# A change to a kernel

A Trainium2 kernel in Tile for eight cores. Each change is traced through the code before it is run; then its result is given, and at the end why.

## The reference

~~~python
import numpy as np
import jax
import jax.numpy as jnp
def _softmax(x, axis=-1):
    return jax.nn.softmax(x, axis=axis)
def _gelu(x):
    return jax.nn.gelu(x, approximate=True)
def _silu(x):
    return jax.nn.silu(x)
def _sigmoid(x):
    return jax.nn.sigmoid(x)
def _layernorm(x, axis=-1, eps=1e-05):
    m = jnp.mean(x, axis=axis, keepdims=True)
    v = jnp.var(x, axis=axis, keepdims=True)
    return (x - m) / jnp.sqrt(v + eps)
def _scatter_add(tgt, idx, src, axis=0):
    return tgt.at[idx].add(src)
def _segment_sum(src, seg, n):
    return jax.ops.segment_sum(src, seg, n)
kernel_name = 'mk_adj_resnorm_d2_adj_r2_a623fd'
def setup_float32(seed: int=0):
    np.random.seed(seed)
    _w = jnp.asarray
    def _rec_inputs():
        import jax
        import jax.numpy as jnp
        _gk = jax.random.key(0)
        x = -0.000929 + 1 * jax.random.normal(jax.random.fold_in(_gk, 1), (8192, 64), jnp.float32)
        _a = jax.random.bernoulli(jax.random.fold_in(_gk, 2), 0.000488281, (8192, 8192))
        _a = jnp.logical_or(_a, jnp.swapaxes(_a, -1, -2))
        _a = jnp.logical_or(_a, jnp.eye(8192, dtype=bool))
        _af = _a.astype(jnp.float32)
        adj = _af
        return (x, adj)
    x, adj = _rec_inputs()
    def _L0_gnn_setup():
        import jax, jax.numpy as jnp
        import numpy as np
        N, D_IN, D_OUT = (8192, 64, 64)
        AVG_DEG = 32.0
        L2_EPS = 1e-12
        key = jax.random.key(0)
        kx, ka, kw, kb = jax.random.split(key, 4)
        X = jax.random.normal(kx, (N, D_IN), dtype=jnp.float32)
        adj = (jax.random.uniform(ka, (N, N)) < AVG_DEG / N).astype(jnp.float32)
        bound = 1.0 / np.sqrt(2 * D_IN)
        W = jax.random.uniform(kw, (2 * D_IN, D_OUT), dtype=jnp.float32, minval=-bound, maxval=bound)
        b = jax.random.uniform(kb, (D_OUT,), dtype=jnp.float32, minval=-bound, maxval=bound)
        return {'X': X, 'adj': adj, 'W': W, 'b': b}
    _L0_gnn_all = _L0_gnn_setup()
    _L0_gnn_in = {k: v for k, v in _L0_gnn_all.items() if k in ('W', 'b')}
    del _L0_gnn_all
    def _L1_gnn_setup():
        import jax, jax.numpy as jnp
        import numpy as np
        N = 8192
        F = 64
        O = 64
        key = jax.random.key(0)
        k1, k2, k3 = jax.random.split(key, 3)
        features = jax.random.normal(k1, (N, F), dtype=jnp.float32)
        adj = jax.random.uniform(k2, (N, N), dtype=jnp.float32)
        W = jax.random.normal(k3, (O, 2 * F), dtype=jnp.float32)
        return {'features': features, 'adj': adj, 'W': W}
    _L1_gnn_all = _L1_gnn_setup()
    _L1_gnn_in = {k: v for k, v in _L1_gnn_all.items() if k in ('W',)}
    del _L1_gnn_all
    return {'x': x, 'adj': adj, 'L0_gnn_W': _L0_gnn_in['W'], 'L0_gnn_b': _L0_gnn_in['b'], 'L1_gnn_W': _L1_gnn_in['W']}
def reference_float32(x, adj, L0_gnn_W, L0_gnn_b, L1_gnn_W):
    import jax
    import jax.numpy as jnp
    def _L0_gnn_ref(X, adj, W, b):
        import jax, jax.numpy as jnp
        import numpy as np
        N, D_IN, D_OUT = (8192, 64, 64)
        AVG_DEG = 32.0
        L2_EPS = 1e-12
        deg = jnp.clip(jnp.sum(adj, axis=1, keepdims=True) + 1.0, 1.0, None)
        h_neigh = (adj @ X + X) / deg
        concat = jnp.concatenate([X, h_neigh], axis=1)
        z = concat @ W + b
        out = jax.nn.relu(z)
        norm = jnp.linalg.norm(out, axis=1, keepdims=True)
        return out / jnp.maximum(norm, L2_EPS)
    def _L1_gnn_ref(features, adj, W):
        import jax, jax.numpy as jnp
        import numpy as np
        N = 8192
        F = 64
        O = 64
        deg = jnp.sum(adj, axis=1, keepdims=True)
        neigh = adj @ features / (deg + 1.0)
        data = jnp.concatenate([features, neigh], axis=-1)
        return data @ W.T
    x = _layernorm(x + _L0_gnn_ref(x, adj, L0_gnn_W, L0_gnn_b), axis=-1)
    x = _layernorm(x + _L1_gnn_ref(x, adj, L1_gnn_W), axis=-1)
    return x
_drawn_inputs = setup_float32
def setup_float32(seed=0):
    import zlib
    import numpy as np
    out = dict(_drawn_inputs(seed))
    spreads = {}
    factors = {'L0_gnn_b': 2.874}
    for name, (base, spread) in spreads.items():
        noise = np.random.default_rng([zlib.crc32(name.encode()), seed]).standard_normal(out[name].shape)
        drawn = base * np.exp(spread * noise) if base else spread * noise
        out[name] = jnp.asarray(drawn.astype(out[name].dtype))
    for name, factor in factors.items():
        out[name] = (out[name] * factor).astype(out[name].dtype)
    return out
def setup_inputs():
    return {k: jnp.asarray(v).astype(jnp.bfloat16) for k, v in setup_float32(0).items()}
def reference(**inputs):
    out = reference_float32(**{k: v.astype(jnp.float32) for k, v in inputs.items()})
    return jax.tree.map(lambda v: v.astype(jnp.bfloat16), out)
~~~

## The kernel

This version passes the check below.

~~~python
from concourse import mybir, masks
import concourse.bass as bass
from concourse.libnrt import PhysicalAddress, get_dma_mask_from_physical, logical_to_physical_core_id
def input_shard_spec():
    return {"adj": (("core_a", "core_b", "hbm"), None), "x": (("core_a", "core_b", "hbm"), None)}
def kernel(tc, ins, outs):
    nc = tc.nc
    bf, f32 = mybir.dt.bfloat16, mybir.dt.float32
    OP = mybir.AluOpType
    AF = mybir.ActivationFunctionType
    x, adj, W0, b0, W1 = (ins[k] for k in ("x", "adj", "L0_gnn_W", "L0_gnn_b", "L1_gnn_W"))
    out = outs[0]
    GROUPS = [list(range(8))]
    NB = 32
    adj_v = adj[:, :].rearrange("(g i rb) (a c) -> rb g a i c", g=4, i=32, rb=8, a=4)
    x_v = x[:, :].rearrange("(p r) f -> p (r f)", p=128)
    out_v = out[:, :].rearrange("(c p r) f -> p c (r f)", c=8, p=128)
    ENG = {mybir.EngineType.DVE, mybir.EngineType.PE, mybir.EngineType.Activation, mybir.EngineType.Pool, mybir.EngineType.SP}
    with (
        tc.tile_pool(name="const", bufs=1) as cp,
        tc.tile_pool(name="ld", bufs=4) as lp,
        tc.tile_pool(name="adjT", bufs=1) as ap_,
        tc.tile_pool(name="work", bufs=3) as wp,
        tc.tile_pool(name="pset", bufs=1, space=bass.MemoryType.PSUM) as pset,
        tc.tile_pool(name="pacc", bufs=2, space=bass.MemoryType.PSUM) as pacc,
        tc.tile_pool(name="pm", bufs=2, space=bass.MemoryType.PSUM) as pm,
    ):
        xo = cp.tile([128, 8, 64], bf, name="xo")
        w0s = cp.tile([64, 2, 64], bf, name="w0s")
        w1r = cp.tile([64, 128], bf, name="w1r")
        bias = cp.tile([128, 64], bf, name="bias")
        nc.sync.dma_start(out=xo[:].rearrange("p t f -> p (t f)"), in_=x_v)
        nc.scalar.dma_start(out=w0s[:], in_=W0[:, :].rearrange("(t k) n -> k t n", t=2))
        eps = cp.tile([128, 1], f32, name="eps")
        warm = cp.tile([128, 1], f32, name="warm")
        nc.vector.memset(eps[:], 1e-5)
        nc.scalar.activation(out=warm[:], in_=eps[:], func=AF.Sqrt)
        yall = [cp.tile([128, 8, 64], bf, name=f"ya{k}") for k in range(8)]
        xw = cp.tile([128, 8, 8, 65], bf, name="xw")
        og = [cp.tile([128, 8, 256], bf, name=f"og{h}") for h in range(2)]
        xwo = cp.tile([128, 8, 65], bf, name="xwo")
        z0 = cp.tile([128, 8, 64], f32, name="z0")
        d2 = cp.tile([128, 8], f32, name="d2")
        e2 = cp.tile([128, 8], f32, name="e2")
        identb = cp.tile([128, 128], bf, name="identb")
        identf = cp.tile([128, 128], f32, name="identf")
        zero = cp.tile([128, 128], bf, name="zero")
        w1c = cp.tile([64, 2, 64], f32, name="w1c")
        ob = [cp.tile([128, 4, 64], bf, name=f"ob{h}") for h in range(2)]
        ms_cm = tc.manual_schedule(engines=ENG)
        ms_cm.__enter__()
        masks.make_identity(nc, identb[:])
        masks.make_identity(nc, identf[:])
        cc_cm = tc.collective(replica_groups=GROUPS, shared_outs=[y[:] for y in yall] + [xw[:], og[0][:], og[1][:]], sems=11)
        cc = cc_cm.__enter__()
        nc.gpsimd.memset(xwo[:, :, 64:65], 1.0)
        nc.vector.memset(zero[:], 0.0)
        xto_p = pset.tile([64, 8, 128], bf, name="xto_p", tag="s0")
        xto = cp.tile([64, 8, 128], bf, name="xto")
        for k in range(8):
            nc.tensor.transpose(out=xto_p[:, k, :], in_=xo[:, k, :], identity=identb[:])
        nc.scalar.copy(out=xto[:, 0:4, :], in_=xto_p[:, 0:4, :])
        nc.vector.tensor_copy(out=xto[:, 4:8, :], in_=xto_p[:, 4:8, :])
        zo_p = [pset.tile([128, 8, 64], f32, name=f"zo_p{t}", tag=f"s{1 + t}") for t in range(2)]
        for t in range(2):
            for k in range(8):
                nc.tensor.matmul(out=zo_p[t][:, k, :], lhsT=xto[:, k, :], rhs=w0s[:, 1 - t, :], start=True, stop=True)
        nc.scalar.copy(out=xwo[:, 0:4, 0:64], in_=zo_p[0][:, 0:4, :])
        nc.vector.tensor_copy(out=xwo[:, 4:8, 0:64], in_=zo_p[0][:, 4:8, :])
        inc = cc.remote_dma_broadcast_einops(
            xw[:].rearrange("p e k f -> p (e k f)"), xwo[:].rearrange("p k f -> p (k f)"), remote_sem=cc.sems[8],
            repeat="R (m e) f -> S (R m) (e f)", sizes={"e": 8},
        )
        cc.wait_inc(cc.sems[8], inc, acquire=[xw[:]])
        nc.scalar.dma_start(out=bias[:], in_=b0[None, :].to_broadcast([128, 64]))
        nc.scalar.dma_start(out=w1r[:], in_=W1[:, :])
        def setup2():
            nc.vector.tensor_tensor(
                out=z0[:], in0=zo_p[1][:], in1=bias[:].unsqueeze(1).to_broadcast([128, 8, 64]), op=OP.add
            )
            wcen = cp.tile([64, 2, 64], f32, name="wcen")
            st, mv = cp.tile([64, 2, 6], f32, name="wst"), cp.tile([64, 2, 2], f32, name="wmv")
            w1p = pm.tile([64, 2, 64], f32, name="w1p", tag="m")
            nc.vector.tensor_copy(out=wcen[:, 0, :], in_=w1r[:, 64:128])
            nc.vector.tensor_tensor(out=wcen[:, 1, :], in0=w1r[:, 0:64], in1=identf[0:64, 0:64], op=OP.add)
            for t in range(2):
                nc.vector.bn_stats(out=st[:, t, :], in_=wcen[:, t, :])
            for t in range(2):
                nc.vector.bn_aggr(out=mv[:, t, :], in_=st[:, t, :])
            for t in range(2):
                nc.vector.tensor_scalar(out=wcen[:, t, :], in0=wcen[:, t, :], scalar1=mv[:, t, 0:1], scalar2=None, op0=OP.subtract)
            for t in range(2):
                nc.tensor.transpose(out=w1p[:, t, :], in_=wcen[:, t, :], identity=identf[0:64, 0:64])
            nc.scalar.copy(out=w1c[:], in_=w1p[:])
            for j in range(4):
                acc2.append(pset.tile([128, 512], f32, name=f"acc2{j}", tag=f"s{j}"))
                nc.tensor.matmul(out=acc2[j][:, 0:128], lhsT=zero[:], rhs=zero[:], start=True, stop=False, skip_group_check=True)
        acc2 = []
        def a2(rb):
            return acc2[rb // 2][:, 64 * (rb % 2):64 * (rb % 2) + 64]
        adjT = [ap_.tile([128, NB, 128], f32, name=f"aT{k}") for k in range(8)]
        aTb = [
            t[:].rearrange("p t i -> p (t i)").bitcast(bf).rearrange("p (t i two) -> p t i two", t=NB, two=2) for t in adjT
        ]
        st8 = [dict() for _ in range(8)]
        def wt(rb, name, shape, dt=f32):
            st8[rb][name] = wp.tile(shape, dt, name=name)
            return st8[rb][name]
        def load_t(rb, g):
            A = lp.tile([128, 1024], f32, name="A")
            nc.sync.dma_start(out=A[:].bitcast(bf), in_=adj_v[rb, g])
            st8[rb][g] = A
        def tr(rb, g, lo=0, hi=NB):
            nc.vector.transpose(
                out=adjT[rb][:, lo:hi, 32 * g:32 * g + 32],
                in_=st8[rb][g][:].rearrange("p (q b) -> p b q", b=NB)[:, lo:hi, :],
            )
        def l1(rb, lo=0, hi=64):
            if lo == 0:
                st8[rb]["acc"] = pacc.tile([128, 65], f32, name="acc")
                nc.tensor.matmul(out=st8[rb]["acc"][:], lhsT=identb[:], rhs=xwo[:, rb, :], start=True, stop=False)
            acc = st8[rb]["acc"]
            for r in range(lo, hi):
                nc.tensor.matmul(
                    out=acc[:], lhsT=aTb[rb][:, r // 2, :, r % 2], rhs=xw[:, r // 8, r % 8, :], start=False, stop=(r == 63)
                )
        def ln_a(rb, fast):
            acc = st8[rb]["acc"]
            d1, z, zr = wt(rb, "d1", [128, 1]), wt(rb, "z", [128, 64]), wt(rb, "zr", [128, 64])
            sq, ss, rn = wt(rb, "sq", [128, 64]), wt(rb, "ss", [128, 1]), wt(rb, "rn", [128, 1])
            nc.vector.tensor_scalar(out=d1[:], in0=acc[:, 64:65], scalar1=1.0, scalar2=None, op0=OP.max)
            nc.vector.scalar_tensor_tensor(out=z[:], in0=z0[:, rb, :], scalar=d1[:], in1=acc[:, 0:64], op0=OP.mult, op1=OP.add)
            nc.scalar.activation(out=zr[:], in_=z[:], func=AF.Relu)
            if fast:
                nc.vector.scalar_tensor_tensor(out=sq[:], in0=z[:], scalar=0.0, in1=z[:], op0=OP.max, op1=OP.mult, accum_out=ss[:])
            else:
                nc.scalar.activation(out=sq[:], in_=zr[:], func=AF.Square, accum_out=ss[:])
            nc.scalar.activation(out=rn[:], in_=ss[:], func=AF.Sqrt)
            nc.scalar.copy(out=d2[:, rb:rb + 1], in_=acc[:, 64:65])
            nc.gpsimd.tensor_scalar(out=e2[:, rb:rb + 1], in0=d2[:, rb:rb + 1], scalar1=d2[:, rb:rb + 1], scalar2=1e-5, op0=OP.mult, op1=OP.mult)
        def ln_b(rb):
            u, n, e1 = wt(rb, "u", [128, 64]), wt(rb, "n", [128, 1]), wt(rb, "e1", [128, 1])
            s = st8[rb]
            nc.vector.scalar_tensor_tensor(out=n[:], in0=s["d1"][:], scalar=1e-12, in1=s["rn"][:], op0=OP.mult, op1=OP.max)
            nc.vector.tensor_scalar(out=e1[:], in0=n[:], scalar1=n[:], scalar2=1e-5, op0=OP.mult, op1=OP.mult)
            nc.vector.scalar_tensor_tensor(out=u[:], in0=xo[:, rb, :], scalar=n[:], in1=s["zr"][:], op0=OP.mult, op1=OP.add)
        def ln_c(rb):
            s = st8[rb]
            st, rs = wt(rb, "st", [128, 6]), wt(rb, "rs", [128, 1])
            nc.vector.bn_stats(out=st[:], in_=s["u"][:].unsqueeze(2).to_broadcast([128, 64, 2]))
            nc.scalar.activation(out=rs[:], in_=st[:, 2:3], func=AF.Sqrt, scale=1.0 / 64, bias=s["e1"][:])
        def ln_d(rb):
            nc.vector.reciprocal(out=st8[rb]["rs"][:], in_=st8[rb]["rs"][:])
        def pe_t(rb):
            ut_p = pm.tile([64, 128], f32, name="ut_p", tag="m")
            nc.tensor.transpose(out=ut_p[:], in_=st8[rb]["u"][:], identity=identf[:])
            ut = wt(rb, "ut", [64, 128])
            nc.scalar.copy(out=ut[:], in_=ut_p[:])
        def pe_y(rb):
            y_p = pm.tile([128, 64], f32, name="y_p", tag="m")
            nc.tensor.matmul(out=y_p[:], lhsT=st8[rb]["ut"][:], rhs=w1c[:, 0, :], start=True, stop=True)
            ymine = wt(rb, "ymine", [128, 64], bf)
            nc.scalar.activation(out=ymine[:], in_=y_p[:], func=AF.Copy, scale=st8[rb]["rs"][:])
            ya = yall[rb]
            inc = cc.remote_dma_broadcast_einops(
                ya[:].rearrange("p e f -> p (e f)"), ymine[:], remote_sem=cc.sems[rb],
                repeat="R (m e) f -> S (R m) (e f)", sizes={"e": 8},
            )
            cc.wait_inc(cc.sems[rb], inc, acquire=[ya[:]])
        def pe_s0(rb):
            rd = wt(rb, "rd", [128, 1])
            nc.gpsimd.tensor_scalar(out=rd[:], in0=st8[rb]["rs"][:], scalar1=d2[:, rb:rb + 1], scalar2=None, op0=OP.mult)
        def pe_s1(rb):
            s_p = pm.tile([128, 64], f32, name="s_p", tag="m")
            nc.tensor.matmul(out=s_p[:], lhsT=st8[rb]["ut"][:], rhs=w1c[:, 1, :], start=True, stop=True)
            own = wt(rb, "own", [128, 64], bf)
            nc.scalar.activation(out=own[:], in_=s_p[:], func=AF.Copy, scale=st8[rb]["rd"][:])
        def pe_s2(rb):
            nc.tensor.matmul(out=a2(rb), lhsT=identb[:], rhs=st8[rb]["own"][:], start=False, stop=False, skip_group_check=True)
        def l2(k, rb):
            for e in range(8):
                r = 8 * e + k
                nc.tensor.matmul(
                    out=a2(rb), lhsT=aTb[rb][:, r // 2, :, r % 2], rhs=yall[k][:, e, :],
                    start=False, stop=(k == 7 and e == 7), skip_group_check=True,
                )
        for rb in range(8):
            for g in range(4):
                load_t(rb, g)
        pid = nc.sync.partition_id()
        def run(kq):
            for k, q in kq:
                l2(k, q)
        done = set()
        for t in range(8):
            p, pp = t - 1, t - 2
            early, was_early = p >= 3, pp >= 3
            todo = [(k, q) for k in range(pp + 1 if t >= 4 else pp) for q in range(p + 1) if (k, q) not in done]
            if t == 7:
                todo, rest = todo[:9], todo[9:] + [(k, 7) for k in range(6)]
            done.update(todo)
            if t == 1:
                setup2()
            if was_early:
                ln_d(pp)
            tr(t, 0)
            if was_early:
                pe_t(pp)
            if p >= 0:
                l1(p, 0, 20)
            if pp >= 0:
                if not was_early:
                    pe_t(pp)
                    ln_d(pp)
            if p >= 0 and not was_early:
                l1(p, 20, 40)
            if pp >= 0:
                pe_y(pp)
                pe_s0(pp)
            if p >= 0:
                l1(p, 20 if was_early else 40, 64)
            tr(t, 1)
            if pp >= 0:
                pe_s1(pp)
                run(todo[:2])
                pe_s2(pp)
            run(todo[2:])
            if p >= 0 and early:
                ln_a(p, p == 6)
            tr(t, 2)
            if p >= 0:
                if early:
                    ln_b(p)
                else:
                    ln_a(p, False)
            if t < 7:
                if early:
                    ln_c(p)
                tr(t, 3)
                if p >= 0 and not early:
                    ln_b(p)
                    ln_c(p)
        for c in range(4):
            tr(7, 3, 8 * c, 8 * c + 8)
            if c == 0:
                ln_c(6)
                pe_t(6)
            l1(7, 16 * c, 16 * c + 16)
        ln_d(6)
        pe_y(6)
        ln_a(7, True)
        run(rest[:5])
        ln_b(7)
        pe_s0(6)
        pe_t(7)
        ln_c(7)
        ln_d(7)
        run(rest[5:7])
        pe_y(7)
        pe_s0(7)
        pe_s1(6)
        first = rest[7:] + [(6, q) for q in range(8)]
        last = [kq for kq in first if kq[1] >= 4]
        first = [kq for kq in first if kq[1] < 4]
        run(first[:2])
        pe_s2(6)
        run(first[2:])
        pe_s1(7)
        n_early = 6
        run(last[:n_early])
        pe_s2(7)
        run([(7, q) for q in range(4)])
        run(last[n_early:])
        run([(7, q) for q in range(4, 8)])
        n2 = [dict() for _ in range(4)]
        def stat(j):
            s = n2[j]
            s["st"] = cp.tile([128, 2, 3], f32, name=f"st2{j}")
            s["rs"] = cp.tile([128, 2], f32, name=f"rs2{j}")
            s["nb"] = cp.tile([128, 2], f32, name=f"nb2{j}")
            nc.vector.bn_stats(
                out=s["st"][:].rearrange("p h c -> p (h c)"), in_=acc2[j][:, 0:128].rearrange("p (h f) -> p f h", h=2)
            )
            for h in range(2):
                nc.scalar.activation(
                    out=s["rs"][:, h:h + 1], in_=s["st"][:, h, 2:3], func=AF.Sqrt, scale=1.0 / 64,
                    bias=e2[:, 2 * j + h:2 * j + h + 1],
                )
        def norm(j):
            s = n2[j]
            nc.vector.reciprocal(out=s["rs"][:], in_=s["rs"][:])
            if j < 3:
                nc.vector.scalar_tensor_tensor(
                    out=s["nb"][:], in0=s["st"][:, :, 1], scalar=-1.0, in1=s["rs"][:], op0=OP.mult, op1=OP.mult
                )
            for h in range(2):
                o = ob[j // 2][:, 2 * (j % 2) + h, :]
                if h == 0 or j == 3:
                    nc.vector.tensor_scalar(
                        out=o, in0=a2(2 * j + h), scalar1=s["st"][:, h, 1:2], scalar2=s["rs"][:, h:h + 1],
                        op0=OP.subtract, op1=OP.mult,
                    )
                else:
                    nc.scalar.activation(
                        out=o, in_=a2(2 * j + h), func=AF.Identity, scale=s["rs"][:, h:h + 1], bias=s["nb"][:, h:h + 1]
                    )
        def send(h):
            for arm in tc.SwitchCoreId([mybir.EngineType.Pool], n=128):
                rank = arm.logical % 8
                dst = logical_to_physical_core_id(arm.logical - rank)
                to = PhysicalAddress.from_phys(dst)
                mask = get_dma_mask_from_physical(int(arm) % 128, dst)
                cc.remote_dma(
                    og[h][:, rank, :], ob[h][:].rearrange("p a f -> p (a f)"), remote_sem=cc.sems[9 + h],
                    pid=to.pnc, routing_id=to.rid, dma_engine_mask=mask,
                )
                if rank == 0:
                    total = sum(
                        bin(get_dma_mask_from_physical(logical_to_physical_core_id(arm.logical + r), dst)).count("1")
                        for r in range(8)
                    )
                    cc.wait_inc(cc.sems[9 + h], total, acquire=[og[h][:]])
        stat(0)
        stat(1)
        norm(0)
        stat(2)
        norm(1)
        send(0)
        stat(3)
        norm(2)
        norm(3)
        send(1)
        cc_cm.__exit__(None, None, None)
        ms_cm.__exit__(None, None, None)
        with tc.If(pid == 0):
            for h in range(2):
                nc.sync.dma_start(out=out_v[:, :, 256 * h:256 * h + 256], in_=og[h][:])
~~~

## The check

Each version is built for the chip and then run in the instruction-level simulator with its race detector on. The run must end, and the outputs must be finite and agree with the reference within bounds. A version can fail by a data race, a semaphore race, a deadlock, NaN or inf, wrong values, a read of memory that it has not written, or a refusal by the build. The simulator fills memory that was never written with NaN and refuses most reads of bytes that still belong to an earlier tile. Tile gives a tile its slot at its first write; tiles of one tag take their slots in the order in which the code first writes them, while other ready work may be reordered; a deadlock over slots is found when the kernel is built.

## Change 1, to the kernel above

~~~diff
--- before.py
+++ after.py
@@ -12,9 +12,9 @@
     out = outs[0]
     GROUPS = [list(range(8))]
     NB = 32
-    adj_v = adj[:, :].rearrange("(g i rb) (a c) -> rb g a i c", g=4, i=32, rb=8, a=4)
-    x_v = x[:, :].rearrange("(p r) f -> p (r f)", p=128)
-    out_v = out[:, :].rearrange("(c p r) f -> p c (r f)", c=8, p=128)
+    adj_v = adj[:, :].rearrange("(hr gp g i l) (a s h c) -> hr l h gp a i g s c", hr=2, gp=2, g=2, i=32, l=4, a=4, s=2, h=2)
+    x_v = x[:, :].rearrange("(h p l) f -> p h (l f)", h=2, p=128)
+    out_v = out[:, :].rearrange("(c h p l) f -> h p c (l f)", c=8, h=2, p=128)
     ENG = {mybir.EngineType.DVE, mybir.EngineType.PE, mybir.EngineType.Activation, mybir.EngineType.Pool, mybir.EngineType.SP}
     with (
         tc.tile_pool(name="const", bufs=1) as cp,
@@ -29,7 +29,7 @@
         w0s = cp.tile([64, 2, 64], bf, name="w0s")
         w1r = cp.tile([64, 128], bf, name="w1r")
         bias = cp.tile([128, 64], bf, name="bias")
-        nc.sync.dma_start(out=xo[:].rearrange("p t f -> p (t f)"), in_=x_v)
+        nc.sync.dma_start(out=xo[:].rearrange("p (h l) f -> p h (l f)", h=2), in_=x_v)
         nc.scalar.dma_start(out=w0s[:], in_=W0[:, :].rearrange("(t k) n -> k t n", t=2))
         eps = cp.tile([128, 1], f32, name="eps")
         warm = cp.tile([128, 1], f32, name="warm")
@@ -106,24 +106,30 @@
         def wt(rb, name, shape, dt=f32):
             st8[rb][name] = wp.tile(shape, dt, name=name)
             return st8[rb][name]
-        def load_t(rb, g):
-            A = lp.tile([128, 1024], f32, name="A")
-            nc.sync.dma_start(out=A[:].bitcast(bf), in_=adj_v[rb, g])
-            st8[rb][g] = A
-        def tr(rb, g, lo=0, hi=NB):
+        def load_t(rb, j):
+            A = lp.tile([128, 2, 2, 256], f32, name="A")
+            for g in range(2):
+                for c in range(2):
+                    nc.sync.dma_start(out=A[:, g, c].bitcast(bf), in_=adj_v[rb // 4, rb % 4, j // 2, j % 2][:, :, g, c])
+            st8[rb][j] = A
+        def tr(rb, j, lo=0, hi=16):
+            h, gp = divmod(j, 2)
             nc.vector.transpose(
-                out=adjT[rb][:, lo:hi, 32 * g:32 * g + 32],
-                in_=st8[rb][g][:].rearrange("p (q b) -> p b q", b=NB)[:, lo:hi, :],
+                out=adjT[rb][:, 16 * h + lo:16 * h + hi, 64 * gp:64 * gp + 64].rearrange("p t (g i) -> p t g i", g=2),
+                in_=st8[rb][j][:].rearrange("p g s (m t) -> p t g (s m)", t=16)[:, lo:hi],
             )
-        def l1(rb, lo=0, hi=64):
-            if lo == 0:
+        def cols(rb, k, e):
+            return aTb[rb][:, 16 * (k // 4) + 2 * e + k % 4 // 2, :, k % 2]
+        def l1(rb, h, lo=0, hi=8):
+            if (h, lo) == (0, 0):
                 st8[rb]["acc"] = pacc.tile([128, 65], f32, name="acc")
                 nc.tensor.matmul(out=st8[rb]["acc"][:], lhsT=identb[:], rhs=xwo[:, rb, :], start=True, stop=False)
             acc = st8[rb]["acc"]
-            for r in range(lo, hi):
-                nc.tensor.matmul(
-                    out=acc[:], lhsT=aTb[rb][:, r // 2, :, r % 2], rhs=xw[:, r // 8, r % 8, :], start=False, stop=(r == 63)
-                )
+            for e in range(lo, hi):
+                for k in range(4 * h, 4 * h + 4):
+                    nc.tensor.matmul(
+                        out=acc[:], lhsT=cols(rb, k, e), rhs=xw[:, e, k, :], start=False, stop=(k == 7 and e == 7)
+                    )
         def ln_a(rb, fast):
             acc = st8[rb]["acc"]
             d1, z, zr = wt(rb, "d1", [128, 1]), wt(rb, "z", [128, 64]), wt(rb, "zr", [128, 64])
@@ -179,9 +185,8 @@
             nc.tensor.matmul(out=a2(rb), lhsT=identb[:], rhs=st8[rb]["own"][:], start=False, stop=False, skip_group_check=True)
         def l2(k, rb):
             for e in range(8):
-                r = 8 * e + k
                 nc.tensor.matmul(
-                    out=a2(rb), lhsT=aTb[rb][:, r // 2, :, r % 2], rhs=yall[k][:, e, :],
+                    out=a2(rb), lhsT=cols(rb, k, e), rhs=yall[k][:, e, :],
                     start=False, stop=(k == 7 and e == 7), skip_group_check=True,
                 )
         for rb in range(8):
@@ -192,86 +197,63 @@
             for k, q in kq:
                 l2(k, q)
         done = set()
+        def todo(t, hf, ky):
+            r = [
+                (k, q) for k in range(ky) for q in range(t + 1)
+                if (k, q) not in done and (q < t or k < 4 * hf)
+            ]
+            return r
+        def pairs(r):
+            done.update(r)
+            run(r)
         for t in range(8):
             p, pp = t - 1, t - 2
-            early, was_early = p >= 3, pp >= 3
-            todo = [(k, q) for k in range(pp + 1 if t >= 4 else pp) for q in range(p + 1) if (k, q) not in done]
-            if t == 7:
-                todo, rest = todo[:9], todo[9:] + [(k, 7) for k in range(6)]
-            done.update(todo)
-            if t == 1:
+            if p >= 0:
+                l1(p, 1)
+            tr(t, 0)
+            if p >= 0:
+                ln_a(p, p >= 4)
+            if pp >= 0:
+                r = todo(p, 2, pp)
+                pairs(r[:max(2, len(r) // 2)])
+            tr(t, 1)
+            if t == 0:
                 setup2()
-            if was_early:
-                ln_d(pp)
-            tr(t, 0)
-            if was_early:
-                pe_t(pp)
-            if p >= 0:
-                l1(p, 0, 20)
+            if p >= 0:
+                ln_b(p)
+                ln_c(p)
+                pe_t(p)
+            l1(t, 0)
+            tr(t, 2)
+            if p >= 0:
+                ln_d(p)
+                pe_y(p)
+                pe_s0(p)
+                pe_s1(p)
             if pp >= 0:
-                if not was_early:
-                    pe_t(pp)
-                    ln_d(pp)
-            if p >= 0 and not was_early:
-                l1(p, 20, 40)
-            if pp >= 0:
-                pe_y(pp)
-                pe_s0(pp)
-            if p >= 0:
-                l1(p, 20 if was_early else 40, 64)
-            tr(t, 1)
-            if pp >= 0:
-                pe_s1(pp)
-                run(todo[:2])
-                pe_s2(pp)
-            run(todo[2:])
-            if p >= 0 and early:
-                ln_a(p, p == 6)
-            tr(t, 2)
-            if p >= 0:
-                if early:
-                    ln_b(p)
-                else:
-                    ln_a(p, False)
+                pairs(todo(p, 2, pp + 1))
+            if p >= 0:
+                pe_s2(p)
             if t < 7:
-                if early:
-                    ln_c(p)
                 tr(t, 3)
-                if p >= 0 and not early:
-                    ln_b(p)
-                    ln_c(p)
-        for c in range(4):
+        for c in range(2):
             tr(7, 3, 8 * c, 8 * c + 8)
-            if c == 0:
-                ln_c(6)
-                pe_t(6)
-            l1(7, 16 * c, 16 * c + 16)
-        ln_d(6)
-        pe_y(6)
+            l1(7, 1, 4 * c, 4 * c + 4)
         ln_a(7, True)
-        run(rest[:5])
+        r = todo(7, 2, 6)
+        pairs(r)
         ln_b(7)
-        pe_s0(6)
-        pe_t(7)
         ln_c(7)
         ln_d(7)
-        run(rest[5:7])
+        pe_s0(7)
+        r = todo(7, 2, 7)
+        pairs(r[:2])
+        pe_t(7)
         pe_y(7)
-        pe_s0(7)
-        pe_s1(6)
-        first = rest[7:] + [(6, q) for q in range(8)]
-        last = [kq for kq in first if kq[1] >= 4]
-        first = [kq for kq in first if kq[1] < 4]
-        run(first[:2])
-        pe_s2(6)
-        run(first[2:])
         pe_s1(7)
-        n_early = 6
-        run(last[:n_early])
+        pairs(r[2:])
         pe_s2(7)
-        run([(7, q) for q in range(4)])
-        run(last[n_early:])
-        run([(7, q) for q in range(4, 8)])
+        run([(7, q) for q in range(8)])
         n2 = [dict() for _ in range(4)]
         def stat(j):
             s = n2[j]
@@ -334,4 +316,4 @@
         ms_cm.__exit__(None, None, None)
         with tc.If(pid == 0):
             for h in range(2):
-                nc.sync.dma_start(out=out_v[:, :, 256 * h:256 * h + 256], in_=og[h][:])
+                nc.sync.dma_start(out=out_v[h], in_=og[h][:])
~~~

### Trace

1. Hunks in order.
- `adj_v`, `x_v`, `out_v`: new node order (halves h, then partition, then l).
- x load: `xo` viewed as [128,2,256].
- `load_t`: `A` becomes [128,2,2,256] f32 with four DMAs per tile. `tr` takes 4-D views with a t range of 16. `cols` is new. `l1` gains `h` and an e/k loop.
- `l2`: uses `cols`.
- Main loop: rewritten with `todo`/`pairs`; `setup2` moves to t=0, `pe_y(p)` moves one trip earlier, and the tail is rewritten. This touches `acc` (2 banks), tag m (2 banks), s0..s3, `sems[0..7]` and the `wp` tags.
- Output: `out_v[h]`.

2. Node map of x. Local node = 512h+4p+l, and `xo[:, 4h+l]` holds it. Both DMA sides are [128,2,256]. The broadcast `"R (m e) f -> S (R m) (e f)"` sends source partition 8m+e of core R to partition 16R+m, slot e. So `xw[16R+m, e, k]` is global node 1024R+512h+32m+4e+l, with k=4h+l.

3. Columns of adj. 4·2·2·512 = 8192; column = 2048a+1024s+512h+c, so R=2a+s and c=32m+4e+l. As f32 pairs, c/2 = 16m+2e+l//2. `"p g s (m t)"` with t=16 gives t=2e+l//2, and the low bit is l%2. The block transpose puts input position (s m) on partition 32a+16s+m = 16R+m. That matches step 2. `cols` reads `16 * (k // 4) + 2 * e + k % 4 // 2` and `k % 2`. For k=6, e=3 it gives index 16+6+1=23, parity 0; h=1, l=2 gives t=6+1=7 in half 1, so 23. The two agree.

4. Rows. 2·2·2·32·4 = 1024; row = 512hr+256gp+128g+4i+l. Tile rb=4hr+l holds partitions 64gp+32g+i, which is 512hr+4(64gp+32g+i)+l, the same node as `xo[:, rb]`. `tr` writes columns `64 * gp` onward split (g i). Output: `ob[h]` holds rb=4h..4h+3, and `out_v[h]` is [128,8,256] over (c, l f) at row 1024c+512h+4p+l. This agrees.

5. Operand legality. `adj_v[rb // 4, rb % 4, j // 2, j % 2]` leaves a,i,g,s,c; `[:, :, g, c]` leaves [4,32,512], against `A[:, g, c].bitcast(bf)` of [128,512]. All four (g,s) quarters are loaded, 4·512 = 2048 bf16, so all of `A` is written. Can (s m) merge? s steps 256 and m steps 16 with count 16, so 16·16=256: one dim of 32. The transpose input is [128,16,2,32] with steps 1,512,16; the output is [128,16,2,32] with steps 128,32,1. There are three free dims, the partition is dim 0 only, f32 in SBUF. That fits the operand form which the Trainium skill gives in "SBUF — State Buffer" (partition from dim 0, later dims as element steps).

6. `A` slots. 4 KiB each, 4 slots, unchanged. Loads run in order (rb, j), and `tr` runs j=0,1,2,3 for each t, with (7,3) in two pieces. Tile 4 waits for `tr(0,0)`, which needs only tile 0. The order of releases matches the order of claims, so there is no cycle.

7. Coverage of adjT before use. `l1(t, 0)` follows tr(t,0), tr(t,1), which are h=0 with gp=0 and 1: indices 0..15 and all 128 columns. `l1(p, 1)` opens the next trip after tr(p,2), tr(p,3). In the tail, c=0 writes 16..23 in columns 64..127, and `l1(7, 1, 0, 4)` reads 16+2e+(0 or 1), e≤3, so up to 23. c=1 covers 24..31. Columns 0..63 come from tr(7,2).

8. `acc` group. It starts with the identb matmul only for (h,lo)=(0,0); c=0 of the tail has h=1, so there is no restart. The matmul count is 32+32, and the last one is e=7,k=7 with stop. Could a foreign start clear the bits in between? Each `acc` has its own bank; tag m and acc2 are other banks (4+2+2=8). acc(t) opens after `ln_a(p)` is written, and two slots exist.

9. `setup2` at t=0. It reads `bias`, `w1r`, `zo_p[1]`, `identf`, `zero`, all written earlier in the code. acc2 takes s0..s3: xto_p, zo_p[0] and zo_p[1] have their last readers (the xto copies, the xwo copies, the z0 add) written before the new first writes. The 128-column start matmul sets the bits of both halves, and later matmuls only add. `ln_a(0)` at t=1 finds z0, and the first l2 comes at t=2.

10. Is `yall[k]` received before l2 reads it? Trip t=2: p=1, pp=0; `todo(p, 2, pp)` is empty, and the later `todo(1,2,1)` gives (0,0),(0,1); pe_y(0) ran in trip 1. Trip 5: the first list has k≤2, q≤4, the second k≤3; pe_y(3) ran in trip 4. Only q≤p is used, whose adjT is complete. Trip 7: k≤5, q≤6, with pe_y(5) from trip 6. After trip 7 42 pairs are done. The tail adds (0..5,7)=6, (6,0..7)=8 after pe_y(6) of trip 7, and (7,0..7)=8 after pe_y(7). The total is 64, none twice: `done` filters, and the part that `r[:max(2, len(r) // 2)]` leaves out is not marked.

11. Own terms. pe_s2(0..6) runs in trips 1..7 and pe_s2(7) in the tail, each once, before `stat`. For each p the chain is ln_a, ln_b, ln_c, pe_t, ln_d, pe_y, pe_s0, pe_s1, pe_s2; `rs` is inverted by ln_d before both its uses. For 7, pe_s0 precedes pe_t, but needs only rs and d2.

12. Could in-order engines lock? Every read follows its write in code order, and every reused slot of tag m and of `wp` (with 3) has its last reader written before the next claim: ut_p by the copy, y_p and s_p by their ACT reads, `own` by pe_s2 in the same trip. If the exchange wait delays Pool before pe_s0, the exchange depends on each core's earlier work only, so no wait points forward. The queue that carries wait_inc is not printed.

13. Exchanges. Each `sems[rb]` is used by one broadcast, all cores run the same sequence, and each `ya` is written once. ymine slots recycle at rb+3 as before, and bringing pe_y forward leaves one send per trip. A second increment able to meet a wait is absent: indices 0..7, 8, 9, 10 stay distinct.

14. `fast` for p≥4: the sum of max(z,0)·z equals the sum of relu², written to `ss` before Sqrt reads it. Inputs z,z are SBUF f32 at the same start.

15. Weighing. Layout, coverage, pair count and slot order all close. The riskiest new access is the 4-D `tr` view together with `cols`; the match 32a+16s+m = 16R+m with t=2e+l//2 closes it. What is left is an unseen builder rule on the transpose view. The forecast is a pass.

Verdict before the run: it passes the check (chance of passing: 88 in 100).

### Result

The version passed the check.

## Why change 1 passed

A near version gave wrong values:

~~~text
AssertionError: relative error 1.235210e+00 > 2e-2
assert 1.2352095400524918 < 0.02
~~~

From that version to this one:

~~~diff
--- before.py
+++ after.py
@@ -225,9 +225,8 @@
                 pe_t(p)
             l1(t, 0)
-            if p >= 0:
+            tr(t, 2)
+            if p >= 0:
+                ln_d(p)
                 pe_y(p)
-            tr(t, 2)
-            if p >= 0:
-                ln_d(p)
                 pe_s0(p)
                 pe_s1(p)
~~~

The fragile place is `rs`, one buffer with two meanings. `ln_c` fills it with a square root, the deviation of `u`. `ln_d` overwrites it in place with the reciprocal. `pe_y` uses it as `scale=st8[rb]["rs"][:]` for the broadcast `ymine`, and `pe_s0` multiplies it into `rd` for the own term. Both need the reciprocal. The passing version writes `ln_d(p)` before `pe_y(p)` and `pe_s0(p)` in each trip, and `ln_d(7)` before both in the tail.

The near version writes `pe_y(p)` first and `ln_d(p)` after `tr(t, 2)`. For blocks 0 to 6, `ymine` is then scaled by the deviation and not by its reciprocal. Every core receives those finite but wrong rows, and `l2` adds them, while `pe_s0` still gets the right factor. Tile orders accesses by the code: the early read takes the old contents, so no race or NaN arises. This matches `relative error 1.235210e+00 > 2e-2`. The message names no buffer, but the version differs only in these lines, and moving `tr(t, 2)` changes no value. The rule comes from the code: an in-place overwrite gives each reader the value at its place in program order.

The relayout also holds: `adj_v`, `tr` and `cols` give the node that `xw` and `yall` hold.

The trace in hindsight. Step 11 decided it: it lists ln_c, pe_t, ln_d, pe_y, pe_s0 and says that `rs` is inverted before both uses, which is the order the near version breaks. The recounts agree: 42+6+8+8=64 pairs, 4+2+2=8 banks, index 23 for k=6, e=3. Step 12 left open which queue carries `wait_inc`; by default it executes nothing and holds no engine, and later accesses to `ya` wait, so Pool is not delayed before `pe_s0` by it. The doubt in step 15 about the transpose view is settled for the build and the simulator; a chip was not run.

To carry over. When stages of a software pipeline are reordered around a buffer that is overwritten in place, such as a deviation turned into its reciprocal, check for each reader which of the two values its place in the code gives it.
